# A change to a kernel

A Trainium2 kernel in raw Bass. Each change is traced through the code before it is run; then its result is given, and at the end why.

## The inputs

The reference program's inputs, by name, type and shape:

~~~text
x: float32 [16, 128, 128]
ctx_768: float32 [16, 77, 96]
mask_BxS_bk0: bool [16, 128]
g_xattn: float32 [2]
g_ffn: float32 [2]
L0_xattn_wq: float32 [128, 128]
L0_xattn_bq: float32 [128]
L0_xattn_wk: float32 [96, 128]
L0_xattn_bk: float32 [128]
L0_xattn_wv: float32 [96, 128]
L0_xattn_bv: float32 [128]
L0_xattn_wo: float32 [128, 128]
L0_xattn_bo: float32 [128]
L0_ffn_w1: float32 [8, 512, 128]
L0_ffn_w2: float32 [8, 128, 256]
L0_ffn_router_w: float32 [8, 128]
L1_xattn_Wq: float32 [128, 128]
L1_xattn_Wkv: float32 [256, 96]
L1_ffn_W_r: float32 [128, 128]
L1_ffn_W_k: float32 [128, 128]
L1_ffn_W_v: float32 [128, 128]
L1_ffn_mu_r: float32 [128]
L1_ffn_mu_k: float32 [128]
~~~

## The kernel

This version passes the check below. Parts that the changes do not touch are left out, as marked.

~~~python
from contextlib import ExitStack
import concourse.bass as bass
from concourse import mybir
F32 = mybir.dt.float32
F32R = mybir.dt.float32r
U8 = mybir.dt.uint8
ALU = mybir.AluOpType
ACT = mybir.ActivationFunctionType
AX = mybir.AxisListType
P = 128
KM = 64
KR = 16
LN_EPS = 1e-5
def flamingo_kernel(nc, x, ctx_768, mask_BxS_bk0, g_xattn, g_ffn, wq0, bq0, wk0, bk0, wv0, bv0, wo0, bo0,
                    w1, w2, router_w, wq1, wkv1, w_r, w_k, w_v, mu_r, mu_k, out):
    B, S, D = x.shape
    _, S2, DC = ctx_768.shape
    E, I2, _ = w1.shape
    I = I2 // 2
    H = 16
    DH = D // H
    SCALE = float(DH) ** -0.5
    NR = S2 - KM
# ... lines 24 to 29 stand in the diff
    with ExitStack() as ctx:
        def sb(name, shape, dt=F32, stack=ctx):
# ... lines 32 to 41 stand in the diff
        veps = sb("veps", [P, B])
        rstd_valid = sb("rstd_valid", [P, B])
        neg_half = sb("neg_half", [P, B])
        bns = sb("bns", [P, B, 2, 3])
        st = sb("st", [P, 3, B])
        ident = sb("ident", [P, P])
        tg = sb("tg", [P, 4])
# ... lines 49 to 54 stand in the diff
        bq_col = sb("bq_col", [P, 1])
        wo_tg = sb("wo_tg", [P, D])
        bias_bc = sb("bias_bc", [P, D])
        wq1T = sb("wq1T", [P, D])
        valid = sb("valid", [P, B])
# ... lines 60 to 74 left out
        def finish_stats(dve, stats_step):
            even, odd = bns[:, :, 0, :], bns[:, :, 1, :]
            dve.tensor_tensor(st[:, 0, :], even[:, :, 1], odd[:, :, 1], ALU.subtract).then_inc(stats_step, 1)
            dve.tensor_tensor(st[:, 1, :], even[:, :, 1], odd[:, :, 1], ALU.add).then_inc(stats_step, 1)
            dve.tensor_tensor(st[:, 2, :], even[:, :, 2], odd[:, :, 2], ALU.add).then_inc(stats_step, 1)
            dve.wait_ge(stats_step, 3)
            dve.tensor_scalar(mv[:, :, 0], st[:, 1, :], 0.5, None, ALU.mult).then_inc(stats_step, 1)
            dve.scalar_tensor_tensor(st[:, 0, :], st[:, 0, :], 0.25, st[:, 0, :], ALU.mult, ALU.mult
                                     ).then_inc(stats_step, 1)
            dve.wait_ge(stats_step, 5)
            dve.scalar_tensor_tensor(mv[:, :, 1], st[:, 2, :], 1.0 / D, st[:, 0, :], ALU.mult, ALU.add
                                     ).then_inc(stats_step, 1)
        def finish_rstd(pool, stats_step, eps_added):
            pool.wait_ge(stats_step, 6)
            pool.tensor_scalar(veps[:], mv[:, :, 1], LN_EPS, 1.0, ALU.add, ALU.mult).then_inc(eps_added, 1)
            pool.wait_ge(eps_added, 1)
# ... lines 91 to 106 stand in the diff
        sm = sb("sm", [P, 2, H])
        rc = sb("rc", [P, 2, H])
        rx = sb("rx", [P, 2, P])
        with ExitStack() as su:
            yrep = sb("yrep", [DC, B, 2, P], stack=su)
            w1_sb = sb("w1_sb", [P, E, 4, P], stack=su)
            wk01 = sb("wk01", [DC, 2, D], stack=su)
            wv01 = sb("wv01", [DC, 2, D], stack=su)
            w2_sb = sb("w2_sb", [P, E, I], stack=su)
            wq1_sb = sb("wq1_sb", [P, D], stack=su)
            wkv_sb = sb("wkv_sb", [P, 2, DC], stack=su)
# ... lines 118 to 122 left out
            bo_row = sb("bo_row", [1, D], stack=su)
            bo_tg = sb("bo_tg", [1, D], stack=su)
            ones_row = sb("ones_row", [1, P], stack=su)
            g_sb = sb("g_sb", [P, 4], stack=su)
            mask_u8 = sb("mask_u8", [B, P], U8, stack=su)
# ... lines 128 to 134 stand in the diff
            w_loaded = [sem(f"w_loaded{i}", su) for i in range(E // 2)]
            zeroed = sem("zeroed", su)
            ident_ready = sem("ident_ready", su)
            masks_step = sem("masks_step", su)
            yT_done = sem("yT_done", su)
# ... lines 140 to 156 left out
            stats = sem("stats", su)
            stats_step = sem("stats_step", su)
            eps_added = sem("eps_added", su)
            bias_done = sem("bias_done", su)
            SMALL = 19
            YG = [range(0, 6), range(6, 12), range(12, B)]
# ... lines 163 to 169 stand in the diff
                        (ffn_sb[:, 0, :], w_r), (ffn_sb[:, 1, :], w_k), (ffn_sb[:, 2, :], w_v),
                        (router_sb[:], router_w), (mask_u8[:], mask_BxS_bk0),
                        (bq_col[:], bq0.rearrange("(d o) -> d o", o=1)),
                        (bk_col[:], bk0.rearrange("(d o) -> d o", o=1)),
                        (bv_col[:], bv0.rearrange("(d o) -> d o", o=1)),
# ... lines 175 to 178 left out
                    ):
                        sp.dma_start(dst, src).then_inc(small_loaded, 16)
                    for q in range(NQ):
                        sp.dma_start(xs[:, 4 * q:4 * q + 4, :], x_dram[:, 4 * q:4 * q + 4, :]).then_inc(x_loaded[q], 16)
                    for pair in range(E // 2):
                        es = slice(2 * pair, 2 * pair + 2)
                        sp.dma_start(w1_sb[:, es], w1[es].rearrange("e (k o) i -> o e k i", o=P)
                                     ).then_inc(w_loaded[pair], 16)
                        sp.dma_start(w2_sb[:, es], w2[es].rearrange("e h i -> h e i")).then_inc(w_loaded[pair], 16)
                @block.gpsimd
                def _(pool):
                    pool.memset(ident[:], 0.0).then_inc(zeroed, 1)
                    pool.memset(head_mask[:], 1.0).then_inc(zeroed, 1)
                    pool.memset(main_mask[:], 1.0).then_inc(zeroed, 1)
# ... lines 193 to 202 left out
                    pool.affine_select(out=ident[:], in_=ident[:], compare_op=ALU.not_equal, fill=1.0, base=0,
                                       pattern=[[-1, P]], channel_multiplier=1).then_inc(ident_ready, 1)
                    n = 0
                    for mask, step, pat in ((head_mask, DH, [[-DH, H]]), (main_mask, P // 2, [[-P // 2, 2], [0, DH]]),
                                            (rest_mask, KR, [[-KR, 8]])):
                        pool.affine_select(out=mask[:], in_=mask[:], compare_op=ALU.is_ge, fill=0.0, base=0,
                                           pattern=pat, channel_multiplier=1).then_inc(masks_step, 1)
                        n += 1
                        pool.wait_ge(masks_step, n)
                        pool.affine_select(out=mask[:], in_=mask[:], compare_op=ALU.is_ge, fill=0.0, base=step - 1,
                                           pattern=[[-s, c] for s, c in pat], channel_multiplier=-1
                                           ).then_inc(masks_step, 1)
# ... lines 215 to 217 left out
                    for base in (0, -E):
                        pool.affine_select(out=sel_f, in_=sel_f, compare_op=ALU.not_equal, fill=1.0, base=base,
                                           pattern=[[-1, E], [0, P]], channel_multiplier=1).then_inc(masks_step, 1)
                        n += 1
                        pool.wait_ge(masks_step, n)
# ... lines 223 to 230 stand in the diff
                    finish_rstd(pool, stats_step, eps_added)
                @block.tensor
                def _(pe):
                    pe.wait_ge(ident_ready, 1)
                    pe.wait_ge(y_loaded, 16)
                    for n, group in enumerate(YG):
                        for i, b in enumerate(group):
                            mm = pe.transpose(pbank(n)[0:DC, i * S2:(i + 1) * S2], y_sb[:, b, :], ident[0:S2, 0:S2])
                        mm.then_inc(yT_done, 1)
                    pe.wait_ge(small_loaded, 16 * SMALL)
                    pe.wait_ge(mask_float, 1)
                    pe.transpose(pbank(3)[:, 0:128], wq1_sb[:], ident[:])
                    for i in range(2):
                        pe.transpose(pbank(3)[0:DC, 128 + 128 * i:256 + 128 * i], wkv_sb[:, i, :], ident[:])
                    pe.transpose(pbank(3)[:, 384:384 + B], mask_f, ident[0:B, 0:B])
                    pe.transpose(pbank(3)[:, 400:400 + E], router_sb[:], ident[0:E, 0:E]).then_inc(small_T, 1)
                    for i in range(3):
                        mm = pe.transpose(pbank(4)[:, 128 * i:128 * i + 128], ffn_sb[:, i, :], ident[:])
                    mm.then_inc(small_T, 1)
# ... lines 250 to 252 left out
                    for layer in range(2):
                        for group in YG:
                            if n >= 3:
                                pe.wait_ge(k_copied, n - 2)
                            w = len(group) * S2
                            pe.matmul(pbank(5 + n % 3)[:, 0:w], wk01[:, layer, :],
# ... lines 259 to 261 left out
                    for b in range(B):
                        if b >= 2:
                            pe.wait_ge(v_copied_dve if b % 2 else v_copied_act, b // 2)
                        for part in range(2):
                            mm = pe.matmul(pbank(b % 2)[:, 256 * part:256 * part + 256], yrep[:, b, part, :],
                                           wv01[:], start=True, stop=True)
                        mm.then_inc(v_done, 1)
# ... lines 269 to 272 left out
                    for pair in range(E // 2):
                        pe.wait_ge(w_loaded[pair], 32)
                        for g in range(3):
# ... lines 276 to 280 left out
                            for i in range(4):
                                src = (w1_sb[:, 2 * pair + g, i, :] if g < 2 else
                                       w2_sb[:, 2 * pair + i // 2, P * (i % 2):P * (i % 2) + P])
                                mm = pe.transpose(pbank(3 + n % 2)[:, P * i:P * i + P], src, ident[:])
                            mm.then_inc(wT_done, 1)
                            n += 1
                @block.scalar
                def _(act):
                    act.wait_ge(small_loaded, 16 * SMALL)
                    act.activation(tg[:], g_sb[:], ACT.Tanh).then_inc(tg_ready, 1)
                    for n, group in enumerate(YG):
                        act.wait_ge(yT_done, n + 1)
                        act.copy(yT[:, group[0]:group[-1] + 1, :],
                                 pbank(n)[0:DC, 0:len(group) * S2]).then_inc(yT_copied, 1)
                    act.wait_ge(small_T, 1)
                    act.copy(wk01[:, 1, :], pbank(3)[0:DC, 128:256]).then_inc(small_copied, 1)
                    act.copy(wv01[:, 1, :], pbank(3)[0:DC, 256:384]).then_inc(small_copied, 1)
                    act.copy(wq1T[:], pbank(3)[:, 0:128]).then_inc(small_copied, 1)
                    act.copy(valid[:], pbank(3)[:, 384:384 + B])
                    act.wait_ge(zeroed, 12)
                    act.copy(routerh[:, 0:E], pbank(3)[:, 400:400 + E]).then_inc(router_high, 1)
                    act.wait_ge(small_T, 2)
                    act.copy(w_rT[:], pbank(4)[:, 0:128])
                    act.copy(w_kT[:], pbank(4)[:, 128:256])
                    act.copy(w_vT[:], pbank(4)[:, 256:384]).then_inc(small_copied, 1)
                    n = 0
                    for layer in range(2):
                        for group in YG:
                            act.wait_ge(k_done, n + 1)
                            act.activation(kT[:, layer, group[0]:group[-1] + 1, :],
                                           pbank(5 + n % 3)[:, 0:len(group) * S2], ACT.Identity,
                                           bias=bk_col[:] if layer == 0 else 0.0).then_inc(k_copied, 1)
                            n += 1
                    for b in range(0, B, 2):
                        act.wait_ge(v_done, b + 1)
                        act.copy(vc[:, b].rearrange("p a l d -> p (a l d)"), pbank(0)).then_inc(v_copied_act, 1)
                    act.wait_ge(bias_done, 1)
                    act.copy(bias_bc[:], pbank(2)[:, 0:D])
                    for n in range(3 * E // 2):
                        pair, g = n // 3, n % 3
                        act.wait_ge(wT_done, n + 1)
                        act.copy(w1h[:, 2 * pair + g, :] if g < 2 else
                                 w2h[:, 2 * pair:2 * pair + 2].rearrange("p e k d -> p (e k d)"),
                                 pbank(3 + n % 2)).then_inc(wT_high, 1)
                @block.vector
# ... lines 326 to 331 stand in the diff
                    dve.tensor_scalar(wo_tg[:], wo_sb[:], tg[:, 0:1], None, ALU.mult).then_inc(scaled, 1)
                    dve.tensor_scalar(bo_tg[:], bo_row[:], tg[0:1, 0:1], None, ALU.mult).then_inc(scaled, 1)
                    dve.tensor_scalar(bv_bc, ones_pp, bv_col[:, 0:1], None, ALU.mult).then_inc(scaled, 1)
                    dve.wait_ge(yT_copied, 3)
                    dve.tensor_copy(yrep[:, :, 0, :].rearrange("c b (r k) -> c b r k", r=2),
                                    yT[:, :, 0:KM].unsqueeze(2).to_broadcast([DC, B, 2, KM])).then_inc(yrep_ready, 1)
                    dve.tensor_copy(yrep[:, :, 1, :].rearrange("c b (r k) -> c b r k", r=8)[:, :, :, 0:NR],
                                    yT[:, :, KM:S2].unsqueeze(2).to_broadcast([DC, B, 8, NR])).then_inc(yrep_ready, 1)
# ... lines 340 to 342 left out
                    for b in range(B):
# ... lines 344 to 349 left out
                        dve.bn_stats(bns[:, b].rearrange("p a s -> p (a s)"), xs[:, b, :]).then_inc(stats, 1)
                    dve.wait_ge(stats, B)
# ... lines 352 to 358 left out
        def attention(layer):
            with ExitStack() as at:
                def s_(name):
                    return sem(f"{name}{layer}", at)
                xn_ready = s_("xn_ready")
                bias_added = s_("bias_added")
                xnT_done = s_("xnT_done")
                xnT_ready = s_("xnT_ready")
                q_done = s_("q_done")
                q_ready = s_("q_ready")
# ... lines 369 to 375 stand in the diff
                part_sum = s_("part_sum")
                sum_ready = s_("sum_ready")
                recip_ready = s_("recip_ready")
                rx_ready = s_("rx_ready")
                rT_done = s_("rT_done")
                rT_ready = s_("rT_ready")
                pT_done = s_("pT_done")
                pT_ready = s_("pT_ready")
# ... lines 384 to 390 stand in the diff
                stats_step = s_("stats_step")
                eps_added = s_("eps_added")
                tile_xs = xs[:].rearrange("p (g u) d -> p g u d", u=2)
                tile_mv = mv[:].rearrange("p (g u) s -> p g u s", u=2)
                tile_bns = bns[:].rearrange("p (g u) a s -> p g u (a s)", u=2)
                tile_rstd = rstd[:].rearrange("p (g u) -> p g u", u=2)
# ... lines 397 to 418 stand in the diff
                    with eng.Fori(2, B // 2 - 1) as g:
                        for u in range(2):
                            body(g, u, 2 * g + u)
                    for t in range(B - 2, B + 3):
                        body(t // 2, t % 2, t)
                def stage(t, k):
                    return not isinstance(t, int) or k <= t < B + k
                with nc.Block() as block:
# ... lines 427 to 513 stand in the diff
                                    pe.matmul(out_ps, oT[:, u, :], wo_tg[:], start=True, stop=True
# ... lines 515 to 541 stand in the diff
                                    act.activation(part, part, ACT.Exp, scale=SCALE).then_inc(exp_done, 1)
                                    if n == 1 and stage(t, 2) and layer == 1:
                                        act.wait_ge(pv_done, t - 1)
                                        act.copy(oT[:, u, :], o_ps).then_inc(oT_ready, 1)
                            elif stage(t, 2) and layer == 1:
                                act.wait_ge(pv_done, t - 1)
                                act.copy(oT[:, u, :], o_ps).then_inc(oT_ready, 1)
                        slots(act, body)
                    @block.vector
                    def _(dve):
                        def normalise(g, u, t):
                            factor = tile_rstd if layer == 0 else tile_rstd_valid
                            dve.tensor_scalar(xn[:, u, :], tile_xs[:, g, u, :], tile_mv[:, g, u, 0:1],
                                              factor[:, g, u:u + 1], ALU.subtract, ALU.mult).then_inc(xn_ready, 1)
# ... lines 556 to 609 stand in the diff
                                dve.wait_ge(sum_ready, t)
                                dve.reciprocal(rc[:, v, :], sm[:, v, :]).then_inc(recip_ready, 1)
                                dve.wait_ge(recip_ready, t)
                                if layer == 0 and stage(t, 3):
                                    dve.wait_ge(rT_done, t - 2)
                                dve.tensor_scalar(rx[:, v, :].rearrange("p (h d) -> p h d", h=H),
                                                  rc[:, v, :].unsqueeze(2).to_broadcast([P, H, DH]),
                                                  1.0 if layer == 0 else tg[:, 1:2], None, ALU.mult
                                                  ).then_inc(rx_ready, 1)
                        if layer == 1:
                            dve.tensor_tensor(rstd_valid[:], rstd[:], valid[:], ALU.mult).then_inc(factor_ready, 1)
# ... lines 621 to 623 left out
                        dve.wait_ge(stats, B)
                        finish_stats(dve, stats_step)
        attention(0)
        with ExitStack() as mo:
# ... lines 628 to 632 left out
            sg = pT[:, 0:1024].rearrange("p (u n) -> p u n", u=2)
# ... lines 634 to 650 left out
            xn_ready = sem("m_xn_ready", mo)
# ... lines 652 to 672 left out
            res_done = sem("m_res_done", mo)
            stats = sem("m_stats", mo)
# ... lines 675 to 704 left out
            with nc.Block() as block:
                @block.tensor
                def _(pe):
                    def inner(q, j, n):
                        e, half = j // 2, j % 2
                        if not (isinstance(n, int) and n < 2):
# ... lines 711 to 713 left out
                        for ps, off in ((gate_ps(j), half * P), (up_ps(j), I + half * P)):
                            wh, wl = w1h[:, e, off:off + P], w1l[:, e, off:off + P]
                            pe.matmul(ps, wl, xTh[:, q, :], start=True, stop=False)
                            pe.matmul(ps, wh, xTl[:, q, :], start=False, stop=False)
                            mm = pe.matmul(ps, wh, xTh[:, q, :], start=False, stop=True)
                        mm.then_inc(h_done, 1)
                    def spread(q, j, n):
                        if not (isinstance(n, int) and n < 2):
# ... lines 722 to 726 left out
                    def outer(q, j, n):
                        e, half, u = j // 2, j % 2, j % 4
                        pe.wait_ge(y_low, n + 1)
                        if j == 0 and not (isinstance(q, int) and q == 0):
# ... lines 731 to 743 left out
                    def prepare(g, piece):
                        if piece == 1:
                            pe.wait_ge(xn_ready, 4 * g + 4)
                            if not isinstance(g, int):
                                pe.wait_ge(res_done, g - 1)
                            for i in range(4):
                                mm = pe.transpose(col_ps[:, P * i:P * i + P], xm[:, i, :], ident[:])
                            mm.then_inc(xT_done, 1)
# ... lines 752 to 759 left out
                        if piece == 4:
                            pe.wait_ge(lgT_ready, g + 1)
                            for i in range(4):
                                mm = pe.transpose(col_ps[:, P * i:P * i + P], lgT[:, P * i:P * i + P], ident[:])
                            mm.then_inc(routed, 1)
                        if piece == 9:
                            pe.wait_ge(comb_ready, g + 1)
                            for i in range(4):
                                mm = pe.transpose(row_ps[0:2 * E, P * i:P * i + P], comb2[:, i, :], ident[:])
                            mm.then_inc(combT_done, 1)
                    def finish(q, j):
                        if isinstance(q, int) and j < LAG:
                            outer(q, UNITS - LAG + j, q * UNITS + UNITS - LAG + j)
                        if j == 4:
                            pe.wait_ge(oT_ready, q + 1)
                            pe.wait_ge(route_step, STEPS * q + STEPS)
                            for i in range(4):
                                mm = pe.transpose(col_ps[:, P * i:P * i + P], om[:, P * i:P * i + P], ident[:])
                            mm.then_inc(o_done, 1)
                    program(pe, unit, prepare, finish)
                @block.scalar
                def _(act):
                    def high(j, n):
# ... lines 783 to 785 left out
                        act.copy(yh[:, j % 4, :], yv[:, j % 2, :]).then_inc(y_high, 1)
# ... lines 787 to 791 left out
                    def prepare(g, piece):
                        if piece == 1:
                            act.wait_ge(xT_done, g + 1)
                            act.copy(xTh[:, g, :], col_ps).then_inc(xT_high, 1)
                        if piece == 3:
                            act.wait_ge(lgT_done, g + 1)
                            act.copy(lgT[:], row_ps).then_inc(lgT_ready, 1)
# ... lines 799 to 801 left out
                        if piece == 9:
                            act.wait_ge(combT_done, g + 1)
                            act.copy(combT[0:2 * E, g, :], row_ps[0:2 * E, :]).then_inc(combT_ready, 1)
                    def finish(q, j):
                        if isinstance(q, int) and j == 0:
                            high(UNITS - 1, q * UNITS + UNITS - 1)
                        if j == 2:
                            act.wait_ge(down_done, q * UNITS + UNITS)
                            act.copy(om, mo_ps).then_inc(oT_ready, 1)
# ... lines 811 to 822 left out
                def _(dve):
                    def unit(q, j, n):
                        u = j % 2
                        dve.wait_ge(silu_done, n + 1)
                        dve.tensor_tensor(au[:, u, :], sg[:, u, :], up_ps(j), ALU.mult).then_inc(up_done, 1)
# ... lines 828 to 831 left out
                        dve.tensor_tensor(yv[:, u, :], au[:, u, :], cb_ps, ALU.mult).then_inc(y_done, 1)
                    def prepare(g, piece):
# ... lines 834 to 838 left out
                        if piece == 0:
                            for i in range(4):
                                dve.tensor_scalar(xm[:, i, :], q_xs[:, g, i, :], q_mv[:, g, i, 0:1],
                                                  q_rstd[:, g, i:i + 1], ALU.subtract, ALU.mult).then_inc(xn_ready, 1)
# ... lines 843 to 871 left out
                    def finish(q, j):
                        if j == 5:
                            dve.wait_ge(o_done, q + 1)
                            dve.tensor_tensor(q_xs[:, q], q_xs[:, q], col_ps.rearrange("p (i d) -> p i d", i=4),
                                              ALU.add).then_inc(res_done, 1)
                            dve.wait_ge(res_done, q + 1)
                            dve.wait_ge(silu_done, UNITS)
                            for i in range(4):
                                dve.bn_stats(q_bns[:, q, i, :], q_xs[:, q, i, :]).then_inc(stats, 1)
                    program(dve, unit, prepare, finish)
                    dve.wait_ge(stats, B)
                    finish_stats(dve, stats_step)
        attention(1)
        with ExitStack() as ff:
            xn = sb("xn_f", [P, 2, 4, D], stack=ff)
            xT = sb("xT_f", [P, 2, 4, P + 1], stack=ff)
            pr = sb("prev_r", [P, 2, 512], stack=ff)
# ... lines 889 to 896 left out
            xn_ready = sem("f_xn_ready", ff)
# ... lines 898 to 908 left out
            res_done = sem("f_res_done", ff)
            with nc.Block() as block:
# ... lines 911 to 914 left out
                def _(dve):
                    def mix(n):
# ... lines 917 to 919 left out
                        for i in range(4):
                            b = 4 * n + i
                            dve.tensor_scalar(xn[:, u, i, :], xs[:, b, :], mv[:, b, 0:1], rstd[:, b:b + 1],
                                              ALU.subtract, ALU.mult).then_inc(xn_ready, 1)
# ... lines 924 to 926 left out
                        for dst, col in ((pr, 2), (pk, 3)):
                            dve.tensor_scalar(dst[:, u, :].rearrange("p (i t) -> p i t", i=4), prev,
                                              mus[:, col:col + 1], None, ALU.mult).then_inc(prev_ready, 1)
# ... lines 930 to 962 left out
                def _(pe):
                    def first(n):
# ... lines 965 to 967 left out
                        for i in range(4):
                            pe.wait_ge(xn_ready, 4 * n + i + 1)
                            mm = pe.transpose(pbank(u)[:, P * i:P * i + P], xn[:, u, i, :], ident[:])
# ... lines 971 to 978 left out
                    def second(n):
# ... lines 980 to 986 left out
                        for i in range(4):
                            mm = pe.transpose(pbank(u)[:, P * i:P * i + P], ov[:, u, P * i:P * i + P], ident[:])
# ... lines 989 to 995 left out
                def _(act):
                    def gather(n):
                        u = n % 2
                        act.wait_ge(xT_done, n + 1)
                        if n >= 2:
                            act.wait_ge(mix_ready, 2 * (n - 1))
                        act.copy(xT[:, u, :, 1:P + 1], pbank(u).rearrange("p (i t) -> p i t", i=4)
                                 ).then_inc(xT_ready, 1)
# ... lines 1004 to 1024 left out
def kernel(**inputs):
# ... lines 1026 to 1035 left out
    shape = inputs["x"].shape
# ... lines 1037 to 1040 left out
~~~

## The check

Each version is built for the chip and then run in the instruction-level simulator with its race detector on. The run must end, and the outputs must be finite and agree with the reference within bounds. A version can fail by a data race, a semaphore race, a deadlock, NaN or inf, wrong values, a read of memory that it has not written, or a refusal by the build. The simulator fills memory that was never written with NaN and refuses most reads of bytes that still belong to an earlier tile. The race detector takes semaphore waits and drains, with what follows from them, as order. Queue order serves between TensorE's matmuls and transposes, except in the row-tile case below; on another engine it does not order a compute instruction's write after an earlier compute instruction's read, whatever the distance. It also counts as data races, when nothing orders them, two engines on one PSUM bank and 32-partition quadrant, reads included; two matmuls from different row tiles of one tiling mode into one bank and quadrant; and two Pool instructions in which different Q7 cores both read or both write the same 16 partitions, the cores being counted from each operand's start partition. A wait on an engine's compute instruction covers its earlier compute instructions. Most reads of SBUF or PSUM bytes last written under another tensor's name are refused, padding included.

## Change 1, to the kernel above

~~~diff
--- before.py
+++ after.py
@@ -24,6 +24,8 @@
     MAIN, REST = H * KM, H * KR
     COLS = MAIN + REST
     CH = COLS // P
+    RG = P // 32
+    HG = H // RG
     CM = MAIN // P
     NQ = B // 4
     assert S == P and D == P and H * DH == P and 0 < NR <= KR and B % 4 == 0 and E == 8 and I == 2 * P
@@ -32,10 +34,10 @@
             return stack.enter_context(nc.sbuf_tensor(name, shape, dt))
         def sem(name, stack=ctx):
             return stack.enter_context(nc.semaphore(name))
-        bank = [ctx.enter_context(nc.psum_tensor(f"bank{i}", [P, 512], F32)) for i in range(5)]
-        scores_ps = ctx.enter_context(nc.psum_tensor("scores_ps", [P, 3 * 512], F32))
+        bank = [ctx.enter_context(nc.psum_tensor(f"bank{i}", [P, 512], F32)) for i in range(4)]
+        scores_ps = ctx.enter_context(nc.psum_tensor("scores_ps", [P, 4 * 512], F32))
         def pbank(i):
-            return bank[i][:, :] if i < 5 else scores_ps[:, (i - 5) * 512:(i - 4) * 512]
+            return bank[i][:, :] if i < 4 else scores_ps[:, (i - 4) * 512:(i - 3) * 512]
         xs = sb("xs", [P, B, D])
         mv = sb("mv", [P, B, 2])
         rstd = sb("rstd", [P, B])
@@ -49,6 +51,7 @@
         kT = sb("kT", [P, 2, B, S2])
         vc = sb("vc", [P, B, 2, 2, D])
         head_mask = sb("head_mask", [P, H])
+        group_mask = sb("group_mask", [P, HG])
         main_mask = sb("main_mask", [P, 2 * DH])
         rest_mask = sb("rest_mask", [P, 8])
         wq0_sb = sb("wq0_sb", [P, D])
@@ -91,16 +94,14 @@
             pool.tensor_tensor(rstd[:], veps[:], neg_half[:], ALU.pow)
         x_dram = x.rearrange("b t d -> t b d")
         out_dram = out.rearrange("b t d -> t b d")
-        kbd = sb("kbd", [P, 2, COLS])
-        vbd = sb("vbd", [P, 2, COLS + P])
+        kbd = sb("kbd", [P, 2, HG * S2])
+        vbd = sb("vbd", [P, 2, (CM + RG) * 32])
         pr = sb("pr", [P, 2, COLS])
         pT = sb("pT", [P, COLS])
         work = sb("work", [P, 4, 2, D])
         xn, xnT, qT, tmp = (work[:, i] for i in range(4))
         oT = sb("oT", [P, 2, P])
         rT = sb("rT", [P, 2, P])
-        mxm = sb("mxm", [P, 2, H])
-        mxr = sb("mxr", [P, 2, H])
         mx = sb("mx", [P, 2, H])
         smm = sb("smm", [P, 2, H])
         smr = sb("smr", [P, 2, H])
@@ -128,7 +129,7 @@
             yT = pr[0:DC, 0, 0:B * S2].rearrange("p (b k) -> p b k", b=B)
             mask_f = tmp[0:B, 0, :]
             bv_bc, ones_pp = rx[:, 0, :], rx[:, 1, :]
-            y_sb = kbd[0:S2].rearrange("p u c -> p (u c)")[:, 0:B * DC].rearrange("p (b c) -> p b c", b=B)
+            y_sb = sb("y_sb", [S2, B, DC], stack=su)
             sel_f = pT[:, 0:E * P].rearrange("p (e t) -> p e t", e=E)
             y_loaded = sem("y_loaded", su)
             small_loaded = sem("small_loaded", su)
@@ -163,7 +164,7 @@
             with nc.Block() as block:
                 @block.sync
                 def _(sp):
-                    sp.dma_start(y_sb, ctx_768.rearrange("b k c -> k b c")).then_inc(y_loaded, 16)
+                    sp.dma_start(y_sb[:], ctx_768.rearrange("b k c -> k b c")).then_inc(y_loaded, 16)
                     for dst, src in (
                         (wk01[:, 0, :], wk0), (wv01[:, 0, :], wv0), (wq0_sb[:], wq0), (wo_sb[:], wo0),
                         (wq1_sb[:], wq1), (wkv_sb[:], wkv1.rearrange("(l o) c -> o l c", l=2)),
@@ -223,8 +224,6 @@
                     pool.tensor_copy(sel[:], sel_f)
                     pool.memset(combT[:].bitcast(F32), 0.0)
                     pool.memset(vbd[:], 0.0)
-                    pool.wait_ge(yT_done, 3)
-                    pool.memset(kbd[:], 0.0)
                     pool.wait_ge(yrep_ready, 2)
                     pool.wait_ge(k_done, 6)
                     pool.memset(pr[:], 0.0)
@@ -326,6 +325,8 @@
                 def _(dve):
                     dve.wait_ge(small_loaded, 16 * SMALL)
                     dve.tensor_copy(mask_f, mask_u8[:]).then_inc(mask_float, 1)
+                    dve.wait_ge(masks_step, 6)
+                    dve.tensor_reduce(group_mask[:], head_mask[:].rearrange("p (g h) -> p h g", g=RG), AX.X, ALU.add)
                     dve.tensor_scalar(mus[:, 2:4], mus[:, 0:2], -1.0, 1.0, ALU.mult, ALU.add)
                     dve.wait_ge(tg_ready, 1)
                     dve.wait_ge(zeroed, 12)
@@ -369,7 +370,6 @@
                 kbd_ready = s_("kbd_ready")
                 vbd_ready = s_("vbd_ready")
                 scored = s_("scored")
-                part_max = s_("part_max")
                 max_ready = s_("max_ready")
                 shifted = s_("shifted")
                 exp_done = s_("exp_done")
@@ -384,7 +384,7 @@
                 pv_done = s_("pv_done")
                 oT_ready = s_("oT_ready")
                 out_done = s_("out_done")
-                scaled_out = s_("scaled_out")
+                out_read = s_("out_read")
                 factor_ready = s_("factor_ready")
                 res_done = s_("res_done")
                 stats = s_("stats")
@@ -397,22 +397,24 @@
                 tile_rstd_valid = rstd_valid[:].rearrange("p (g u) -> p g u", u=2)
                 tile_kT = kT[:, layer].rearrange("p (g u) k -> p g u k", u=2)
                 tile_vc = vc[:].rearrange("p (g u) a l d -> p g u a l d", u=2)
-                xn_ps = bank[0][:, 0:P]
-                rT_ps = bank[0][:, P:2 * P]
-                q_ps = bank[0][:, 2 * P:3 * P]
-                o_ps = bank[1][:, 0:P]
-                out_ps = bank[1][:, P:2 * P]
-                GROUPS = [(0, 4), (4, 8), (8, CH)]
+                xn_ps, rT_ps = bank[0][:, 0:P], bank[0][:, P:2 * P]
+                o_ps, out_ps, q_ps = (bank[1][:, P * i:P * i + P] for i in range(3))
+                GROUPS = [(bank[2], 0, range(0, CM, 2)), (bank[3], 0, range(1, CM, 2)), (bank[0], 2 * P, range(CM, CH))]
+                def t_after(t, n):
+                    return not isinstance(t, int) or t >= n
+                sc = scores_ps[:].rearrange("p (g c) -> p g c", g=RG)[:, :, 0:HG * S2].rearrange(
+                    "p g (h k) -> p g h k", h=HG)
                 def pr_main(u):
-                    return pr[:, u, 0:MAIN].rearrange("p (h k) -> p h k", h=H)
+                    return pr[:, u, 0:MAIN].rearrange("p (g h k) -> p g h k", g=RG, h=HG)
                 def pr_rest(u):
-                    return pr[:, u, MAIN:COLS].rearrange("p (h k) -> p h k", h=H)[:, :, 0:NR]
+                    return pr[:, u, MAIN:COLS].rearrange("p (g h k) -> p g h k", g=RG, h=HG)[:, :, :, 0:NR]
                 def parts(u):
-                    return pr_main(u)[:, 0:H // 2], pr_main(u)[:, H // 2:H], pr_rest(u)
-                def parts_by_head(m, u):
-                    return m[:, u, 0:H // 2], m[:, u, H // 2:H], m[:, u, :]
-                sc_main = scores_ps[:, 0:MAIN].rearrange("p (h k) -> p h k", h=H)
-                sc_rest = scores_ps[:, MAIN:COLS].rearrange("p (h k) -> p h k", h=H)[:, :, 0:NR]
+                    return pr_rest(u), pr_main(u)[:, 0:RG // 2], pr_main(u)[:, RG // 2:RG]
+                def score_parts():
+                    return sc[:, :, :, KM:S2], sc[:, 0:RG // 2, :, 0:KM], sc[:, RG // 2:RG, :, 0:KM]
+                def max_parts(u):
+                    m = mx[:, u, :].rearrange("p (g h) -> p g h", g=RG)
+                    return m, m[:, 0:RG // 2], m[:, RG // 2:RG]
                 def slots(eng, body):
                     for t in range(4):
                         body(t // 2, t % 2, t)
@@ -427,87 +429,96 @@
                     @block.gpsimd
                     def _(pool):
                         def body(g, u, t):
+                            if stage(t, 3):
+                                xt = tile_xs[:, g - 2 + u, 1 - u, :]
+                                pool.wait_ge(out_read, t - 2)
+                                if layer == 0:
+                                    pool.wait_ge(bias_added, t - 2)
+                                pool.tensor_tensor(xt, xt, tmp[:, 1 - u, :], ALU.add).then_inc(res_done, 1)
                             if stage(t, 0):
                                 if stage(t, 2):
-                                    pool.wait_ge(scored, t - 1)
-                                src = tile_kT[:, g, u, :]
+                                    pool.wait_ge(scored, 2 * (t - 1))
                                 pool.tensor_tensor(
-                                    kbd[:, u, 0:MAIN].rearrange("p (h k) -> p h k", h=H),
-                                    src[:, 0:KM].unsqueeze(1).to_broadcast([P, H, KM]),
-                                    head_mask[:].unsqueeze(2).to_broadcast([P, H, KM]), ALU.mult).then_inc(kbd_ready, 1)
-                                pool.tensor_tensor(
-                                    kbd[:, u, MAIN:COLS].rearrange("p (h k) -> p h k", h=H)[:, :, 0:NR],
-                                    src[:, KM:S2].unsqueeze(1).to_broadcast([P, H, NR]),
-                                    head_mask[:].unsqueeze(2).to_broadcast([P, H, NR]), ALU.mult).then_inc(kbd_ready, 1)
+                                    kbd[:, u, :].rearrange("p (h k) -> p h k", h=HG),
+                                    tile_kT[:, g, u, :].unsqueeze(1).to_broadcast([P, HG, S2]),
+                                    group_mask[:].unsqueeze(2).to_broadcast([P, HG, S2]), ALU.mult).then_inc(kbd_ready, 1)
+                            if stage(t, 0):
+                                if layer == 0:
+                                    pool.wait_ge(xn_ready, t + 1)
+                                    pool.tensor_tensor(tile_xs[:, g, u, :], tile_xs[:, g, u, :], bias_bc[:],
+                                                       ALU.add).then_inc(bias_added, 1)
                                 if stage(t, 2):
                                     pool.wait_ge(pv_done, t - 1)
                                 v = tile_vc[:, g, u, :, layer, :]
                                 pool.tensor_tensor(
-                                    vbd[:, u, 0:CM * (P + 2 * DH)].rearrange("p (c w) -> p c w", c=CM)[:, :, 0:2 * DH],
-                                    v[:, 0, :].rearrange("p (c r) -> p c r", c=CM),
-                                    main_mask[:].unsqueeze(1).to_broadcast([P, CM, 2 * DH]), ALU.mult
+                                    vbd[:, u, 0:CM * 32].rearrange("p (j a w) -> p j a w", j=RG, w=2 * DH)[:, :, 0:4:3, :],
+                                    v[:, 0, :].rearrange("p (j a w) -> p j a w", j=RG, w=2 * DH),
+                                    main_mask[:].unsqueeze(1).unsqueeze(1).to_broadcast([P, RG, 2, 2 * DH]), ALU.mult
                                 ).then_inc(vbd_ready, 1)
                                 pool.tensor_tensor(
-                                    vbd[:, u, MAIN:MAIN + 2 * (P + 8 * DH)].rearrange("p (c w) -> p c w", c=2)[
-                                        :, :, 0:8 * DH].rearrange("p c (h d) -> p c h d", h=8),
+                                    vbd[:, u, CM * 32:(CM + RG) * 32].rearrange("p (c h d) -> p c h d", c=2, h=8),
                                     v[:, 1, :].rearrange("p (c h d) -> p c h d", c=2, h=8),
                                     rest_mask[:].unsqueeze(1).unsqueeze(3).to_broadcast([P, 2, 8, DH]), ALU.mult
                                 ).then_inc(vbd_ready, 1)
-                                if layer == 0:
-                                    pool.wait_ge(xn_ready, t + 1)
-                                    pool.tensor_tensor(tile_xs[:, g, u, :], tile_xs[:, g, u, :], bias_bc[:],
-                                                       ALU.add).then_inc(bias_added, 1)
                         slots(pool, body)
                         finish_rstd(pool, stats_step, eps_added)
                     @block.tensor
                     def _(pe):
+                        def transpose_chunks(u, n):
+                            ps, c0, chunks = GROUPS[n]
+                            for i, c in enumerate(chunks):
+                                mm = pe.transpose(ps[:, c0 + P * i:c0 + P * i + P], pr[:, u, P * c:P * c + P], ident[:])
+                            mm.then_inc(pT_done, 1)
                         def body(g, u, t):
                             if stage(t, 0):
                                 pe.wait_ge(xn_ready, t + 1)
-                                if stage(t, 1):
-                                    pe.wait_ge(q_ready, t)
-                                if stage(t, 3) and layer == 0:
-                                    pe.wait_ge(rT_ready, t - 2)
+                                if stage(t, 3):
+                                    pe.wait_ge(pT_ready, 3 * (t - 2))
+                                    if layer == 0:
+                                        pe.wait_ge(rT_ready, t - 2)
                                 pe.transpose(xn_ps, xn[:, u, :], ident[:]).then_inc(xnT_done, 1)
                             if stage(t, 2):
                                 pe.wait_ge(exp_done, 3 * (t - 1))
                                 if stage(t, 3):
                                     pe.wait_ge(pT_ready, 3 * (t - 2))
-                                for n, (c0, c1) in enumerate(GROUPS):
-                                    for c in range(c0, c1):
-                                        mm = pe.transpose(bank[2 + n][:, P * (c - c0):P * (c - c0) + P],
-                                                          pr[:, u, P * c:P * c + P], ident[:])
-                                    mm.then_inc(pT_done, 1)
+                                transpose_chunks(u, 0)
                             if stage(t, 0):
                                 pe.wait_ge(xnT_ready, t + 1)
-                            if stage(t, 2) and layer == 0:
-                                pe.wait_ge(rx_ready, t - 1)
-                                if not stage(t, 0):
-                                    pe.wait_ge(q_ready, B)
-                                pe.transpose(rT_ps, rx[:, u, :], ident[:]).then_inc(rT_done, 1)
-                            if stage(t, 0):
+                                if stage(t, 3):
+                                    pe.wait_ge(out_read, t - 2)
                                 pe.matmul(q_ps, wq0_sb[:] if layer == 0 else wq1T[:], xnT[:, u, :],
                                           start=True, stop=True).then_inc(q_done, 1)
                             if stage(t, 2):
+                                transpose_chunks(u, 1)
+                                if not stage(t, 0) and layer == 0:
+                                    pe.wait_ge(rT_ready, t - 2)
+                                if layer == 0:
+                                    pe.wait_ge(rx_ready, t - 1)
+                                    pe.transpose(rT_ps, rx[:, u, :], ident[:]).then_inc(rT_done, 1)
+                                transpose_chunks(u, 2)
                                 pe.wait_ge(vbd_ready, 2 * (t - 1))
-                                if stage(t, 3):
+                                if stage(t, 0):
+                                    pe.wait_ge(q_ready, t + 1)
+                                elif stage(t, 3):
                                     pe.wait_ge(out_read, t - 2)
-                                for n, (c0, c1) in enumerate(GROUPS):
+                                for n in range(3):
                                     pe.wait_ge(pT_ready, 3 * (t - 2) + n + 1)
-                                    for c in range(c0, c1):
-                                        mm = pe.matmul(o_ps, vbd[:, u, P * c:P * c + P], pT[:, P * c:P * c + P],
-                                                       start=(c == 0), stop=(c == CH - 1))
+                                    for j in range(RG):
+                                        w = 2 * j + n if n < 2 else CM + j
+                                        c = 4 * n + j if n < 2 else CM + j // 2
+                                        mm = pe.matmul(o_ps[32 * j:32 * j + 32, :], vbd[:, u, 32 * w:32 * w + 32],
+                                                       pT[:, P * c:P * c + P], start=(n == 0), stop=(n == 2))
                                 mm.then_inc(pv_done, 1)
                             if stage(t, 0):
                                 pe.wait_ge(q_ready, t + 1)
-                                pe.wait_ge(kbd_ready, 2 * (t + 1))
-                                if stage(t, 1):
-                                    pe.wait_ge(shifted, 3 * t)
-                                for c0 in range(0, COLS, 512):
-                                    c1 = min(c0 + 512, COLS)
-                                    mm = pe.matmul(scores_ps[:, c0:c1], qT[:, u, :], kbd[:, u, c0:c1],
-                                                   start=True, stop=True)
-                                mm.then_inc(scored, 1)
+                                pe.wait_ge(kbd_ready, t + 1)
+                                for r in range(RG):
+                                    if r % 2 == 0 and stage(t, 1):
+                                        pe.wait_ge(shifted, 3 * (t - 1) + 2 + r // 2)
+                                    mm = pe.matmul(scores_ps[:, 512 * r:512 * r + HG * S2], qT[32 * r:32 * r + 32, u, :],
+                                                   kbd[32 * r:32 * r + 32, u, :], start=True, stop=True)
+                                    if r % 2 == 1:
+                                        mm.then_inc(scored, 1)
                             if stage(t, 2):
                                 pe.wait_ge(oT_ready, t - 1)
                                 if layer == 0:
@@ -515,27 +526,37 @@
                                               ).then_inc(out_done, 1)
                                 else:
                                     pe.transpose(out_ps, oT[:, u, :], ident[:]).then_inc(out_done, 1)
-                        out_read = res_done if layer == 0 else scaled_out
                         slots(pe, body)
                     @block.scalar
                     def _(act):
+                        def gather(t, n):
+                            ps, c0, chunks = GROUPS[n]
+                            act.wait_ge(pT_done, 3 * (t - 2) + n + 1)
+                            act.copy(pT[:, 4 * P * n:4 * P * n + P * len(chunks)], ps[:, c0:c0 + P * len(chunks)]
+                                     ).then_inc(pT_ready, 1)
                         def body(g, u, t):
                             if stage(t, 0):
                                 act.wait_ge(xnT_done, t + 1)
                                 act.copy(xnT[:, u, :], xn_ps).then_inc(xnT_ready, 1)
+                            if stage(t, 3) and layer == 0:
+                                act.wait_ge(out_done, t - 2)
+                                if t_after(t, 5):
+                                    act.wait_ge(res_done, t - 4)
+                                act.copy(tmp[:, 1 - u, :], out_ps).then_inc(out_read, 1)
                             if stage(t, 2):
                                 if stage(t, 3):
                                     act.wait_ge(pv_done, t - 2)
-                                for n, (c0, c1) in enumerate(GROUPS):
-                                    act.wait_ge(pT_done, 3 * (t - 2) + n + 1)
-                                    act.copy(pT[:, P * c0:P * c1], bank[2 + n][:, 0:P * (c1 - c0)]).then_inc(pT_ready, 1)
+                                gather(t, 0)
                             if stage(t, 0):
                                 act.wait_ge(q_done, t + 1)
                                 act.activation(qT[:, u, :], q_ps, ACT.Identity,
                                                bias=bq_col[:] if layer == 0 else 0.0).then_inc(q_ready, 1)
-                            if stage(t, 2) and layer == 0:
-                                act.wait_ge(rT_done, t - 1)
-                                act.copy(rT[:, u, :], rT_ps).then_inc(rT_ready, 1)
+                            if stage(t, 2):
+                                gather(t, 1)
+                                gather(t, 2)
+                                if layer == 0:
+                                    act.wait_ge(rT_done, t - 1)
+                                    act.copy(rT[:, u, :], rT_ps).then_inc(rT_ready, 1)
                             if stage(t, 1):
                                 for n, part in enumerate(parts(1 - u)):
                                     act.wait_ge(shifted, 3 * (t - 1) + n + 1)
@@ -556,54 +577,42 @@
                         def body(g, u, t):
                             v = 1 - u
                             if stage(t, 1):
-                                dve.wait_ge(scored, t)
-                                dve.tensor_reduce(mxm[:, v, :], sc_main, AX.X, ALU.max).then_inc(part_max, 1)
-                                dve.tensor_reduce(mxr[:, v, :], sc_rest, AX.X, ALU.max).then_inc(part_max, 1)
-                            if stage(t, 3):
-                                xt = tile_xs[:, g - 2 + u, v, :]
+                                for half in range(2):
+                                    dve.wait_ge(scored, 2 * (t - 1) + half + 1)
+                                    dve.tensor_reduce(max_parts(v)[1 + half],
+                                                      sc[:, RG // 2 * half:RG // 2 * half + RG // 2], AX.X, ALU.max
+                                                      ).then_inc(max_ready, 1)
+                            if stage(t, 3) and layer == 1:
                                 dve.wait_ge(out_done, t - 2)
-                                if layer == 0:
-                                    dve.wait_ge(bias_added, t - 2)
-                                    dve.tensor_tensor(xt, xt, out_ps, ALU.add).then_inc(res_done, 1)
-                                else:
-                                    dve.tensor_tensor(tmp[:, v, :], out_ps, rx[:, v, :], ALU.mult
-                                                      ).then_inc(scaled_out, 1)
+                                if t_after(t, 5):
+                                    dve.wait_ge(res_done, t - 4)
+                                dve.tensor_tensor(tmp[:, v, :], out_ps, rx[:, v, :], ALU.mult).then_inc(out_read, 1)
                             if stage(t, 1):
-                                dve.wait_ge(part_max, 2 * t)
-                                dve.tensor_tensor(mx[:, v, :], mxm[:, v, :], mxr[:, v, :], ALU.max
-                                                  ).then_inc(max_ready, 1)
-                            if stage(t, 3):
-                                if layer == 0:
-                                    dve.wait_ge(res_done, t - 2)
-                                    dve.wait_ge(pT_ready, 3)
-                                    dve.bn_stats(tile_bns[:, g - 2 + u, v, :], xt).then_inc(stats, 1)
-                                else:
-                                    dve.wait_ge(scaled_out, t - 2)
-                                    dve.tensor_tensor(xt, xt, tmp[:, v, :], ALU.add).then_inc(res_done, 1)
-                            if stage(t, 1):
-                                dve.wait_ge(max_ready, t)
+                                dve.wait_ge(max_ready, 2 * t)
                                 if stage(t, 3):
                                     dve.wait_ge(pT_done, 3 * (t - 2))
-                                for part, ps, m in zip(parts(v), (sc_main[:, 0:H // 2], sc_main[:, H // 2:H], sc_rest),
-                                                       parts_by_head(mx, v)):
-                                    dve.tensor_tensor(part, ps, m.unsqueeze(2).to_broadcast([P, *part.shape[1:]]),
+                                for part, ps, m in zip(parts(v), score_parts(), max_parts(v)):
+                                    dve.tensor_tensor(part, ps, m.unsqueeze(3).to_broadcast(list(part.shape)),
                                                       ALU.subtract).then_inc(shifted, 1)
-                            if stage(t, 3) and layer == 1:
-                                dve.wait_ge(res_done, t - 2)
-                                dve.wait_ge(pT_ready, 3)
-                                dve.bn_stats(tile_bns[:, g - 2 + u, v, :], xt).then_inc(stats, 1)
                             if stage(t, -1) and stage(t, 0):
                                 if stage(t, 1):
                                     dve.wait_ge(xnT_done, t)
                                 normalise(g + u, v, t + 1)
                             if stage(t, 1):
+                                dve.wait_ge(exp_done, 3 * (t - 1) + 1)
+                                dve.tensor_reduce(smr[:, v, :].rearrange("p (g h) -> p g h", g=RG), pr_rest(v), AX.X,
+                                                  ALU.add).then_inc(part_sum, 1)
                                 dve.wait_ge(exp_done, 3 * t)
-                                dve.tensor_reduce(smm[:, v, :], pr_main(v), AX.X, ALU.add).then_inc(part_sum, 1)
-                                dve.tensor_reduce(smr[:, v, :], pr_rest(v), AX.X, ALU.add).then_inc(part_sum, 1)
+                                dve.tensor_reduce(smm[:, v, :].rearrange("p (g h) -> p g h", g=RG), pr_main(v), AX.X,
+                                                  ALU.add).then_inc(part_sum, 1)
                             if stage(t, 2) and layer == 0:
                                 dve.wait_ge(pv_done, t - 1)
                                 dve.wait_ge(rT_ready, t - 1)
                                 dve.tensor_tensor(oT[:, u, :], o_ps, rT[:, u, :], ALU.mult).then_inc(oT_ready, 1)
+                            if stage(t, 3):
+                                dve.wait_ge(res_done, t - 2)
+                                dve.wait_ge(pT_ready, 3)
+                                dve.bn_stats(tile_bns[:, g - 2 + u, v, :], tile_xs[:, g - 2 + u, v, :]).then_inc(stats, 1)
                             if stage(t, 1):
                                 dve.wait_ge(part_sum, 2 * t)
                                 dve.tensor_tensor(sm[:, v, :], smm[:, v, :], smr[:, v, :], ALU.add).then_inc(sum_ready, 1)
~~~

### Trace

1. The diff, in order.
 - Constants RG = 4 and HG = 4 (H = 16, P = 128, DH = 8). Also MAIN = 1024, REST = 256, CM = 8, CH = 10.
 - PSUM becomes 4 single banks plus a 4-bank `scores_ps`; `pbank` is re-indexed.
 - New `group_mask`. `kbd`/`vbd` shrink, `mxm`/`mxr` go, and `y_sb` gets its own buffer.
 - Setup: Pool loses a wait and the `kbd` memset; DVE gains a reduce.
 - `part_max` goes and `scaled_out` becomes `out_read`.
 - Attention: new bank layout and views. The Pool, PE, ACT and DVE bodies are reordered, with row-tiled scores, column-tiled PV, and the residual add moved to Pool.

2. Space. PSUM is 4 + 4 = 8 banks. `pbank(4)` is scores bank 0 and 5..7 follow, the same bank positions as before. `kbd` falls from 10240 bytes to 2·4·S2·4 ≤ 2560, and `vbd` from 11264 to 3072. `y_sb` used to fit inside `kbd`, so it takes at most 10240. The sum shrinks.

3. Does removing `memset(kbd)` leave unwritten bytes? `kbd[:, u, :]` is written whole, HG·S2 columns per tile, before `kbd_ready`. The removed `yT_done` wait guarded only the old `y_sb` overlay. `vbd` keeps its memset and `pr` keeps its waits on `yrep_ready` and `k_done`. Nothing is left uncovered.

4. `group_mask`. The DVE waits `masks_step` 6. Head, main and rest give 2 increments each, all by Pool, so `head_mask` is complete. The reduce sums over g, giving group_mask[p,h] = 1 where (p//8)%4 == h. Its reader, Pool, sits in a later Block, as with `valid`, which also has no increment. Pool's printed mask lines need nothing from DVE, so no cycle forms.

5. Score arithmetic. Row tile r contracts rows 32r..32r+31, which are heads 4r..4r+3, and `kbd` column block h keeps head 4r+h. Output goes to bank 4+r, at most 320 columns. Do the row tiles collide? Each has its own bank, so the rule about different row tiles in one bank and quadrant is not met. Row starts 0/32/64/96 are legal tile positions on the Trainium skill's TensorE page. It also states that matmuls complete in program order, so `scored` at r = 1 covers r = 0.

6. PV indices. `vbd` main is viewed as j = 4, a = 4, w = 16, and `0:4:3` picks a = 0 and 3. That is block 2j columns 0..15 and block 2j+1 columns 16..31; a = 1, 2 stay zero from the memset. Chunk 2j holds heads 4j and 4j+1, chunk 2j+1 the next two. Gather 0 packs chunks 0,2,4,6 into pT slots 0..3, gather 1 packs 1,3,5,7 into 4..7, gather 2 packs 8,9. PV reads c = j, 4+j, 8+j//2 with w = 2j, 2j+1, 8+j. For j = 3: slots 3, 7, 9, heads 12..15, as required.

7. Accumulation. Four groups are open together in bank 1. Does one `start` clear another's bits? Each output is one 32-partition quadrant, and the Trainium skill's PSUM page bounds the clearing to bank × written quadrants. No q or out matmul is issued between n = 0 and n = 2. The groups stay independent.

8. Score handshakes, t = 1: DVE waits `scored` 1 then 2. At t = 5 it waits 9 and 10. `shifted` order is rest, main 0, main 1. PE before r = 0 waits 3(t-1)+2, so rest and main 0 have left banks 4 and 5; before r = 2 it waits 3t. DVE may read banks 6 and 7 while PE writes 4 and 5, which are disjoint. ACT's exps and the DVE sums follow the same part order: rest after 3(t-1)+1, main after 3t.

9. Bank 0 now holds xn, rT and chunks 8, 9. The xn transpose at t waits `pT_ready` 3(t-2) and, in layer 0, `rT_ready` t-2, so ACT's reads of tile t-3 are done. `xnT_ready` t+1 precedes rT and group 2. At t = 16 there is no stage 0: the group-0 block still waits `pT_ready` 42, and the explicit `rT_ready` 14 follows. Gather 2 starts after the third `pT_done`, issued behind the rT transpose. Closed on every trip.

10. Bank 1 holds o, out and q. The q matmul at t waits `out_read` t-2; o_ps of tile t-3 was released by `oT_ready` in the previous PE body. PV waits `q_ready` t+1, or `out_read` when t is 16 or 17. The out matmul waits `oT_ready` t-1. ACT reading q against DVE reading o (layer 0): o is read after `pv_done`, after `q_ready`. In layer 1, DVE reads out before `out_read`, so before q exists. At t = 2, q waits for no `out_read`, but no out existed and q of tile 1 was read before the t = 1 scores.

11. SBUF reuse.
 - `tmp[1-u]`: rewritten for tile t-3 after `res_done` t-4, the Pool read of tile t-5. At t = 4 the wait is on 0; tile 1 is the first user of that slot.
 - `rx` in layer 1: DVE reads it for tmp and later overwrites it. Queue order would not serve, but `res_done` t-2, waited before `bn_stats`, follows Pool's wait on `out_read` t-2.
 - `mx`: the earlier subtract is covered by `exp_done`.
 - `pr`: `pT_done` 3(t-2) and `part_sum` cover its readers.
 - `kbd`: `scored` 2(t-1) is tile t-2. `vbd`: `pv_done` t-1. `pT`: `pv_done` t-2. `qT`: `q_done` lies behind older scores in PE order.

12. Residual add on Pool: index g-2+u, 1-u is tile t-3 (t = 3: g = 1, u = 1, tile 0). It waits `out_read` and, in layer 0, `bias_added` t-2; all operands are SBUF. `bn_stats` waits `res_done` t-2. At t = 18 it handles tile 15.

13. Cycle? Pool at t waits for `out_read` t-2, made by ACT at t (layer 0) from PE's out of body t-1, which needs DVE body t-1. ACT first needs xn of tile t, normalised by DVE in body t-1. Pool then makes `kbd` before it waits `pv_done` t-1, and PE's PV of body t precedes its `kbd_ready` wait and uses `vbd` made in Pool body t-2. In layer 1 DVE makes `out_read` at its body start, needing only scores of body t-1. ACT's `pv_done` t-1 wait comes after all gathers and q. No circle.

14. Operands: the DVE subtract has one PSUM input and three free dims, matching `max_parts` unsqueezed at 3; Pool's `vbd` write also has three. Whether omitted MoE lines name `bank[4]` or `kbd` cannot be settled here.

15. Weighing: no fault survives. The riskiest new access is the group-2 transpose into bank 0 beside xn and rT, closed by `pe.wait_ge(pT_ready, 3 * (t - 2))`, the `rT_ready` t-2 wait and `xnT_ready`. The forecast is a pass.

Verdict before the run: it passes the check (chance of passing: 82 in 100).

### Result

The version passed the check.

## Why change 1 passed

A near version failed with a data race:

~~~text
PsumBankConflict: PSUM bank conflict (core 0): Activation READ(bank0) and the earlier PE WRITE(bank0) both use PSUM bank 0, partitions 0-31, and nothing orders them: the earlier instruction is PE instruction #137 and engine Activation is only synchronized with PE instructions through #136.
Prior Instruction I-674 :  PE Matmult wait:S[rx_ready0]>=1 out=[dt.float32@bank0_set+128:[[512, 128], [1, 128]]] in=[dt.float32@ident_set:[[128, 128], [1, 128]], dt.float32@rx_set:[[256, 128], [1, 128]]] start_tensor_calc=True stop_tensor_calc=True is_transpose=True tile_size=(128, 128) tile_position=(0, 0)  update:S[rT_done0]++1
[cut]
~~~

From that version to this one:

~~~diff
--- before.py
+++ after.py
@@ -493,8 +493,8 @@
                                 if not stage(t, 0) and layer == 0:
                                     pe.wait_ge(rT_ready, t - 2)
-                                transpose_chunks(u, 2)
                                 if layer == 0:
                                     pe.wait_ge(rx_ready, t - 1)
                                     pe.transpose(rT_ps, rx[:, u, :], ident[:]).then_inc(rT_done, 1)
+                                transpose_chunks(u, 2)
                                 pe.wait_ge(vbd_ready, 2 * (t - 1))
                                 if stage(t, 0):
~~~

The tightest place is bank 0 in layer 0, which now holds `xn_ps`, `rT_ps` and, through `GROUPS`, chunks 8 and 9 at columns 256 to 511. PE writes it while ACT reads it, so every ACT read must come after PE's last write there and before its next one.

In the passing order, PE issues `pe.transpose(rT_ps, rx[:, u, :], ident[:]).then_inc(rT_done, 1)` and then `transpose_chunks(u, 2)`. ACT's `gather(t, 2)` waits for `pT_done` 3(t-2)+3, an increment on the last chunk transpose. A wait on an engine's compute instruction covers its earlier compute instructions, so the rT write is covered too. ACT's later `rT_done` wait adds nothing late, and PE's next bank 0 write, in body t+1, waits for `pT_ready` 3(t-1) and `rT_ready` t-1.

The near version issues the chunks first. The third `pT_done` then releases ACT's read while the rT transpose, held by `rx_ready`, is still to come. Its message shows this: the earlier instruction is the PE transpose waiting on `rx_ready0` and updating `rT_done0`, #137, while ACT is synchronised only through #136. That the ACT read is `gather(t, 2)` is likely; the message prints only READ(bank0). The rule, one bank and quadrant for two engines with reads included, is in the check and in the Trainium skill's PSUM page.

On a chip. No chip run of this version is shown, and a pass in the simulator leaves that open.

The trace in hindsight. The forecast was right. Step 9 decided it: "Gather 2 starts after the third `pT_done`, issued behind the rT transpose" is the order the near version breaks.

Step 10 holds, "q of tile 1 was read before the t = 1 scores" included: at t = 2, PV comes after `q_ready` 3, and q after `q_ready` 2, which the t = 1 scores waited for.

Step 11's "`qT`: `q_done` lies behind older scores in PE order" holds. Step 14 left open whether omitted lines name `bank[4]` or `kbd`; the pass shows only that no such use breaks the build or the simulated run. Step 13 is too narrow in "needing only scores of body t-1": in layer 1 DVE also waits for `out_done` t-2, from PE body t-1, and `res_done` t-4, from Pool body t-2. Both come from earlier bodies, so its finding of no circle stands.

To carry over. When a PSUM bank is shared by several outputs of one engine and read by another, check that the waits ahead of each read cover the last write to that bank before the read, so that swapping two transposes cannot leave one behind the wait.
